# A change to a kernel

A Trainium2 kernel in raw Bass. Each change is traced through the code before it is run; then its result is given, and at the end why.

## The inputs

From the reference program:

~~~python
kernel_name = 'mk_conv_preact_d1_conv_nchw256_ec19a6'
_drawn_inputs = setup_inputs
def setup_inputs(seed: int = 0):
    np.random.seed(seed)
    _w = jnp.asarray
    def _rec_inputs():
        import jax
        import jax.numpy as jnp
        _gk = jax.random.key(seed)
        x = -0.0002422 + 1 * jax.random.normal(jax.random.fold_in(_gk, 1), (16, 256, 80, 80), jnp.float32)
        return x
    x = _rec_inputs()
    def _L0_conv_setup():
        import jax, jax.numpy as jnp
        import numpy as np
        NUM_HEADS = 8
        key = jax.random.key(seed)
        ks = jax.random.split(key, 6)
        B, C, H, W = (16, 256, 80, 80)
        N = H * W
        x = jax.random.normal(ks[0], (B, C, H, W), dtype=jnp.float32)
        qkv_w = jax.random.normal(ks[1], (3 * C, C), dtype=jnp.float32) * C ** (-0.5)
        qkv_b = jax.random.normal(ks[2], (3 * C,), dtype=jnp.float32) * 0.02
        pos_enc = jax.random.normal(ks[3], (1, N, C), dtype=jnp.float32) * 0.02
        proj_w = jax.random.normal(ks[4], (C, C), dtype=jnp.float32) * C ** (-0.5)
        proj_b = jax.random.normal(ks[5], (C,), dtype=jnp.float32) * 0.02
        return {'x': x, 'qkv_w': qkv_w, 'qkv_b': qkv_b, 'pos_enc': pos_enc, 'proj_w': proj_w, 'proj_b': proj_b}
    _L0_conv_all = _L0_conv_setup()
    _L0_conv_in = {k: v for k, v in _L0_conv_all.items() if k in ('qkv_w', 'qkv_b', 'pos_enc', 'proj_w', 'proj_b', )}
    del _L0_conv_all
    return {
        "x": x,
        "L0_conv_qkv_w": _L0_conv_in["qkv_w"],
        "L0_conv_qkv_b": _L0_conv_in["qkv_b"],
        "L0_conv_pos_enc": _L0_conv_in["pos_enc"],
        "L0_conv_proj_w": _L0_conv_in["proj_w"],
        "L0_conv_proj_b": _L0_conv_in["proj_b"],
    }
def setup_inputs(seed=0):
    import zlib
    import numpy as np
    out = dict(_drawn_inputs(seed))
    spreads = {}
    factors = {'L0_conv_pos_enc': 8.0, 'L0_conv_proj_b': 2.705}
    for name, (base, spread) in spreads.items():
        noise = np.random.default_rng([zlib.crc32(name.encode()), seed]).standard_normal(out[name].shape)
        drawn = base * np.exp(spread * noise) if base else spread * noise
        out[name] = jnp.asarray(drawn.astype(out[name].dtype))
    for name, factor in factors.items():
        out[name] = (out[name] * factor).astype(out[name].dtype)
    return out
~~~

## The kernel

This version passes the check below. Parts that the changes do not touch are left out, as marked.

~~~python
from contextlib import ExitStack
import numpy as np
import concourse.bass as bass
from concourse import mybir
B, C, H, W = 16, 256, 80, 80
N = H * W
HEADS = 8
HD = C // HEADS
P = 128
CC = C // P
GROUP = C // 32
BLK = 512
HALF = BLK // 2
TILES = HALF // P
NBLK = 1 + N // BLK
LAST = NBLK - 1
NHB = N // HALF
HPC = P // HD
GRP1 = 16
QSLOTS = 13
WIN = 12
GN_EPS = 1e-5
Z_EPS = 1e-6
def build(nc, x, wqk_d, wv_d, pw_d, bq_d, bk_d, bv_d, pb_d, pos, ident_d, gavg_d, hmask_d, bmask_d, esel_d, posb_d, y):
    F32 = mybir.dt.float32
    F32R = mybir.dt.float32r
    ALU = mybir.AluOpType
    ACT = mybir.ActivationFunctionType
    AX = mybir.AxisListType
    ctx = ExitStack()
    with ctx:
        def sb(name, shape, dt=F32):
            return ctx.enter_context(nc.sbuf_tensor(name, shape, dt))
        def ps(name, shape):
            return ctx.enter_context(nc.psum_tensor(name, shape, F32))
        def sem(name):
            return ctx.enter_context(nc.semaphore(name))
# ... lines 38 to 53 left out
        uhl = sb("uhl", [P, 2, CC, BLK], F32R)
        wqk = sb("wqk", [P, 2, CC, 2 * C], F32R)
        wv = sb("wv", [P, CC, C])
        pw = sb("pw", [P, CC, C])
# ... lines 58 to 61 left out
        mt = sb("mt", [P, CC, C])
        kvm = sb("kvm", [P, CC, P])
        swin = sb("swin", [P, CC, WIN + 32])
        ident = sb("ident", [P, P])
        gavg = sb("gavg", [P, P])
        hmask = sb("hmask", [P, HPC])
        consts = sb("consts", [P, 3])
        ones, zeps, halves3 = consts[:, 0:1], consts[:, 1:2], consts[:, 2:3]
        biases = sb("biases", [P, 3, CC])
        bq, bv, pb = (biases[:, i, :] for i in range(3))
        ksc = sb("ksc", [P, CC])
        stats = sb("stats", [P, CC, NBLK, 6])
        mv = sb("mv", [P, CC, 2])
        landing = sb("landing", [P, 1])
        gmean = sb("gmean", [P, CC])
        gdev = sb("gdev", [P, CC])
        gvar = sb("gvar", [P, CC])
        gtmp = sb("gtmp", [P, CC])
        grs = sb("grs", [P, CC])
        rstd = sb("rstd", [P, CC])
        nbias = sb("nbias", [P, CC])
        banks8 = ps("banks8", [P, 8, BLK])
        psG = banks8[:, 0:2, :]
        psX = banks8[:, 2:5, :]
        psT = banks8[:, 5, :]
        psK = banks8[:, 6:8, :]
        pairs = (psK, banks8[:, 4:6, :])
        zd = nc.dram_tensor("z_rows", (2, P, BLK), F32, kind="Internal").ap()
        zd_tail = nc.dram_tensor("z_tail_rows", (HPC * CC, HALF), F32, kind="Internal").ap()
        g_loaded = sem("g_loaded")
        w_loaded = sem("w_loaded")
        late_loaded = sem("late_loaded")
        x_last = [sem(f"x_last{i}") for i in range(8)]
        y_last = [sem(f"y_last{i}") for i in range(8)]
        z_last = [sem(f"z_last{i}") for i in range(5)]
        x_first = [sem(f"x_first{i}") for i in range(4)]
        xs_landed = [sem(f"xs_landed{i}") for i in range(3)]
        xa_landed = [sem(f"xa_landed{i}") for i in range(3)]
        xr_landed = [sem(f"xr_landed{i}") for i in range(4)]
        y_stored = [sem(f"y_stored{i}") for i in range(4)]
        pos_landed = [sem(f"pos_landed{i}") for i in range(3)]
        pos_stored = [sem(f"pos_stored{i}") for i in range(3)]
        pos_added = sem("pos_added")
        w_high = sem("w_high")
        xh_first = sem("xh_first")
        xn_half = sem("xn_half")
        warm_ready = sem("warm_ready")
        w_low = sem("w_low")
        bvm_ready = sem("bvm_ready")
        bpb_done = sem("bpb_done")
        setup_done = sem("setup_done")
        first_stats = sem("first_stats")
        stats_done = sem("stats_done")
        gn_step = sem("gn_step")
        gn_mean = sem("gn_mean")
        gn_var = sem("gn_var")
        gn_spread = sem("gn_spread")
        gn_sqrt = sem("gn_sqrt")
        gn_newton = sem("gn_newton")
        gn_ready = sem("gn_ready")
        xn_ready = sem("xn_ready")
        xh_ready = sem("xh_ready")
# ... lines 124 to 160 left out
        out_ready = sem("out_ready")
        def by_head(flat):
            return flat.rearrange("p (g h d) -> p g d h", h=HPC, d=HD)
        def by_part(flat):
            return flat.rearrange("p (g d h) -> p g d h", h=HPC, d=HD)
        pos_raw = xr[:, 1:3].rearrange("p s c n -> p (s c) n")
        wqk_raw = xr[:, 0]
# ... lines 168 to 175 left out
        def in_bank(bank):
            return bank.rearrange("p (c n) -> p c n", c=CC)
        def size(t):
            return HALF if t == LAST else BLK
        def tokens(t):
            return bass.ds(t * BLK, size(t))
        def x_part(b, t):
            return x[b, :, :, tokens(t)].rearrange("c p n -> p c n")
        def halves(t):
            return (2 * t,) if t == LAST else (2 * t, 2 * t + 1)
        def tail_or(tail, ring, t, slots):
            return tail if t == LAST else ring[:, t % slots]
        def xs_of(t):
            return tail_or(xs_tail[:], xs, t, 2)
        def xa_of(t):
            return tail_or(xa_tail[:], xa, t, 2)
        def xr_of(t):
            return tail_or(xr_tail[:], xr, t, 3)
# ... lines 194 to 197 left out
        def last_slot(t):
            return 7 if t == LAST else t % 7
        def last_no(t):
            return 16 if t == LAST else 16 * (t // 7 + 1)
        def res_of(n, t):
            return last_of(t) if n == B - 1 else xr_of(t)
        def hl_of(t):
            return tail_or(hl_tail[:], hl, t, 4)
        def q_of(n, t):
            if (n, t) == (B - 1, LAST - 1):
                return posb[:, 0:CC]
            return q_tail[:, n % 2] if t == LAST else q[:, ((NBLK - 1) * n + t) % QSLOTS]
        def q_gone(n, t):
            return (n - 2, LAST) if t == LAST else divmod((NBLK - 1) * n + t - QSLOTS, NBLK - 1)
        def xn_of(n, t):
            return xn[:, (NBLK * n + t) % 2, :, 0:size(t)]
        def par(n, h):
            return (NHB * n + h) % 2
        def zb_of(t):
            return zb[:, t % 2, :, 0:size(t)]
        def half_no(n, h):
            return NHB * n + h + 1
        def blk_no(n, t):
            return NBLK * n + t + 1
        def two_no(n, t, m):
            return CC * (NBLK * n + t) + m + 1
        def landed2(n, t):
            return 16 * (n + 1) if t == LAST else 16 * ((NBLK - 1) // 2 * n + t // 2 + 1)
        def landed3(n, t):
            return 16 * (n + 1) if t == LAST else 16 * ((NBLK - 1) // 3 * n + t // 3 + 1)
        def pos_slot(n, h):
            return (NHB * n + h) % 3
        def pos_no(n, h):
            return 16 * ((NHB * n + h) // 3 + 1)
        def zb_no(n, t):
            return 16 * ((NBLK - 1) // 2 * n + t // 2 + 1)
        def slot2(t):
            return 2 if t == LAST else t % 2
        def slot3(t):
            return 3 if t == LAST else t % 3
        def wait(eng, s, v):
            if v > 0:
                eng.wait_ge(s, v)
        def first(n):
            return n == 0
# ... lines 243 to 256 left out
        def q_at(n, t):
            return (n, t - 2) if t >= 2 else (n - 1, t + NBLK - 2)
        def has_q(n, t):
            return n > 0 or t >= 2
        def stats_at(n, t):
            if first(n):
                plan = ((0, 1), (2, 3), (4, 5), (6,), (7,), (8,), (9,), (10,), (11, 12))
            else:
                plan = ((5,), (), (6,), (), (7,), (8,), (9,), (10, 11), (12,))
            ahead = ((0,), (1, 2), (3,), (4,))
            found = [(n + 1, s) for s in plan[t]] if t < 9 else [(n + 2, s) for s in ahead[t - 9]]
            return [(sn, s) for sn, s in found if sn < B]
        block = ctx.enter_context(nc.Block())
        @block.sync
        def _(sp):
            early = [(wqk_raw, wqk_d.rearrange("c p n -> p c n")), (ident[:], ident_d),
                     (bq[:], bq_d.rearrange("(h d) c -> d h c", h=HPC))]
            late = [(wv[:], wv_d.rearrange("c p n -> p c n")), (pw[:], pw_d.rearrange("c p n -> p c n")), (bmask, bmask_d),
                    (hmask[:], hmask_d.rearrange("(h d) x -> d h x", h=HPC)), (bv[:], bv_d), (pb[:], pb_d)]
            def load_xa(n, t):
                sp.dma_start(xa_of(t), x_part(n, t)).then_inc(xa_landed[slot2(t)], 16)
            def load_xs(n, t):
                sp.dma_start(xs_of(t), x_part(n, t)).then_inc(xs_landed[slot2(t)], 16)
            def load_last(t):
                s = last_slot(t)
                if t in (4, 5, 6):
                    sp.wait_ge(y_stored[t - 4], landed3(B - 2, t + 5))
                elif 7 <= t < LAST:
                    sp.wait_ge(y_last[s], last_no(t) - 16)
                sp.dma_start(last_of(t), x_part(B - 1, t)).then_inc(x_last[s], 16)
            def store_last(t):
# ... lines 288 to 385 left out
            def step(n, t):
                if has_zb(n, t):
                    load_xr(*zb_at(n, t))
                next_pos(n, 2 * t)
                if t != 1 and has_zb(n, t):
                    load_zb(*zb_at(n, t))
                for sn, s in stats_at(n, t):
                    next_xs(sn, s)
                if t == 5 and n + 1 < B:
                    wait(sp, stats_done, NBLK * n)
                    load_xs(n + 1, LAST)
                if n == B - 1 and t == 1:
                    sp.wait_ge(stats_done, NBLK * (B - 1))
                    for i in (0, 1, LAST):
                        load_last(i)
                if t == 1 and not first(n):
                    store_z(n - 1, 0)
                if first(n) and t == 3:
                    load_xa(1, 0)
                    load_xa(1, 1)
                if t == 8 and not first(n):
                    wait(sp, xn_ready, NBLK * n)
                    load_xa(n, LAST)
                if not first(n) and t < LAST:
                    next_xa(n, t + 1)
                elif n + 1 < B and t == LAST:
                    next_xa(n + 1, 0)
                if t < LAST:
                    next_pos(n, 2 * t + 1)
                if has_out(n, t) and (n, t) != (B - 1, LAST):
                    store_y(*out_of(n, t))
                if t == 1 and not first(n):
                    load_zb(n - 1, 0)
                if t == 5 and not first(n):
                    store_z(n - 1, 1)
            def batch(n):
                for t in range(NBLK):
                    step(n, t)
            for t in range(NBLK):
                if t >= 4:
                    sp.wait_ge(x_first[t % 4], 16 * (t // 4))
                sp.dma_start(q_of(0, t), x_part(0, t)).then_inc(x_first[t % 4], 16)
                if t == 3:
                    sp.dma_start(gavg[:], gavg_d).then_inc(g_loaded, 16)
            for dst, src in early:
                sp.dma_start(dst, src).then_inc(w_loaded, 16)
            for i in range(TILES):
                sp.dma_start(bk_b[:, i, :], bk_d.partition_broadcast(P)).then_inc(w_loaded, 16)
            for h in range(4):
                load_raw(h)
            for dst, src in late:
                sp.dma_start(dst, src).then_inc(late_loaded, 16)
            for t in range(2):
                load_xs(1, t)
            for n in range(B):
                if n == 1:
                    sp.wait_ge(setup_done, 1)
                    sp.wait_ge(w_low, 1)
                batch(n)
            load_xr(B - 2, LAST)
# ... lines 446 to 476 left out
        def _(pe):
            mm = nc.tensor.matmul
            def gn_group_mean(n):
                pe.wait_ge(g_loaded, 16)
                if n == 1:
                    pe.wait_ge(setup_done, 1)
                pe.wait_ge(gn_step, 4 * n + 1)
                mm(psX[:, 1, 0:CC], gavg[:], mv[:, :, 0], start=True, stop=True).then_inc(gn_mean, 1)
            def gn_group_var(n):
                pe.wait_ge(gn_spread, n + 1)
                mm(psX[:, 1, 0:CC], gavg[:], gvar[:], start=True, stop=True).then_inc(gn_var, 1)
            def transpose_and_k(n, h):
                t, tok = h // 2, h % 2 * HALF
# ... lines 490 to 500 left out
                if first(n) and h == 0:
                    pe.wait_ge(w_low, 1)
                wait(pe, kr_ready, half_no(n, h) - 2)
                for i in range(TILES):
# ... lines 505 to 594 left out
            def out_step(n, t, u):
                on, ot = out_of(n, t)
                qn, qt = q_at(n, t)
                def bank_free(m):
# ... lines 599 to 602 left out
                    elif ot != LAST:
# ... lines 604 to 606 left out
                        elif ot == 7 and on + 2 < B:
                            pe.wait_ge(gn_step, 4 * (on + 2) + 2)
                        elif ot == 8 and on + 2 < B:
                            pe.wait_ge(gn_step, 4 * (on + 2) + 3)
                output(on, ot, u, psX[:, 0:2], bank_free)
            def step(n, t):
                transpose_and_k(n, 2 * t)
                if t:
                    gram(n, 2 * t - 1)
                elif not first(n):
                    gram(n - 1, NHB - 1)
                if (n, t) == (B - 1, LAST):
                    return
                if has_q(n, t):
                    query_a(n, t)
                if has_out(n, t):
                    out_step(n, t, uhl)
                if t < LAST:
                    transpose_and_k(n, 2 * t + 1)
                    if t == 0 and not first(n):
                        wait(pe, out_ready, two_no(n - 2, LAST - 2, CC - 1))
                        key_sums(n - 1, psX[:, 1])
                    gram(n, 2 * t)
                if has_q(n, t):
                    query_b(n, t)
                if t == 0 and not first(n):
                    kv_product(n - 1, psX[:, 1])
                    pe.wait_ge(q_saved, two_no(*q_at(n, t), 0))
                    denominators(n - 1, 0, psX[:, 2])
                if t == 1 and not first(n):
                    wait(pe, out_ready, two_no(n - 2, LAST - 1, CC - 1))
                    m_product(n - 1, psX[:, 1])
                if t == 2 and not first(n):
                    pe.wait_ge(q_saved, two_no(*q_at(n, t), 0))
                    denominators(n - 1, 1, psX[:, 2])
                if first(n) and t == 6:
                    bias_product()
                if t in (9, 10) and n + 1 < B:
                    if not first(n):
                        on, ot = out_of(n, t)
                        pe.wait_ge(out_ready, two_no(on, ot, CC - 1))
                    if t == 9:
                        gn_group_mean(n + 1)
                    else:
                        gn_group_var(n + 1)
            def batch(n):
                for t in range(NBLK):
                    step(n, t)
# ... lines 655 to 659 left out
            def finish(n):
                q2, q1, q0 = LAST - 2, LAST - 1, LAST
                def free(s, v):
                    return lambda: pe.wait_ge(s, v)
                def out_left(t, u, free0, free1):
                    output(n - 2, t, u, psX[:, 0:2], lambda m: (free0, free1)[m]())
                pe.wait_ge(q_saved, two_no(n - 1, q2 - 1, 0))
                query(n - 1, q2, 0, 2)
                gram(n - 1, NHB - 1)
                pe.wait_ge(q_saved, two_no(n - 1, q2 - 1, 1))
                query(n - 1, q2, 1, 0)
                key_sums(n - 1, psT)
                pe.wait_ge(q_saved, two_no(n - 1, q2, 0))
                query(n - 1, q1, 0, 2)
                pe.wait_ge(kr_ready, NHB * n)
                denominators(n - 1, 0, psK[:, 0, :])
                query_to(n - 1, q1, 1, psK[:, 1, :])
                pe.wait_ge(q_saved, two_no(n - 1, q1, 0))
                for m in range(CC):
                    query_to(n - 1, q0, m, psX[:, 2, m * HALF:(m + 1) * HALF])
                out_left(q2 - 1, uhl, free(q_saved, two_no(n - 1, q2, 1)), free(out_ready, two_no(n - 2, q2 - 2, 1)))
                kv_product(n - 1, psT)
                denominators(n - 1, 1, psK[:, 1, :])
                out_left(q2, hl[:, 0], free(out_ready, two_no(n - 2, q2 - 1, 0)), free(out_ready, two_no(n - 2, q2 - 1, 1)))
                m_product(n - 1, psT)
                out_left(q1, hl[:, 1], free(out_ready, two_no(n - 2, q2, 0)), free(out_ready, two_no(n - 2, q2, 1)))
                out_left(q0, uhl, free(out_ready, two_no(n - 2, q1, 0)), lambda: None)
                for t in range(NBLK):
                    def bank_free(m):
                        if t == 0 and m == 0:
                            pe.wait_ge(gt_ready, n)
                        elif t == 1:
                            pe.wait_ge(out_ready, two_no(n - 2, LAST, 1) if m == 0 else two_no(n - 2, q1, 1))
                        elif t > 1:
                            pe.wait_ge(out_ready, two_no(n - 1, t - 2, m))
                    output(n - 1, t, u_last_of[t % 7], psX[:, 0:2] if t % 2 else psG, bank_free)
            def keep_running(k):
                for _ in range(k):
                    mm(psK[:, 1, 0:C], kvm[:, 0, :], kvm[:].rearrange("p c n -> p (c n)"), start=True, stop=True)
            pe.wait_ge(warm_ready, 1)
            pe.wait_ge(first_stats, NBLK - 3)
            keep_running(5)
            gn_group_mean(0)
            keep_running(2)
            gn_group_var(0)
            keep_running(6)
            pe.wait_ge(w_loaded, 16 * 5)
            for n in range(B):
                batch(n)
            finish(B)
        @block.vector
        def _(dve):
            v = nc.vector
            def gn_channels(n):
                dve.wait_ge(first_stats, NBLK)
                wait(dve, stats_done, NBLK * n)
                v.memset(landing[:], 0.0)
                for c in range(CC):
                    last = v.bn_aggr(mv[:, c, :], stats[:, c, :, :].rearrange("p t s -> p (t s)"))
                last.then_inc(gn_step, 1)
            def gn_offsets(n):
                dve.wait_ge(gn_mean, n + 1)
                dve.wait_ge(gn_step, 4 * n + 1)
                v.tensor_scalar(gmean[:], psX[:, 1, 0:CC], -1.0, None, ALU.mult)
                v.tensor_tensor(gdev[:], mv[:, :, 0], psX[:, 1, 0:CC], ALU.subtract).then_inc(gn_step, 1)
            def gn_variance(n):
                dve.wait_ge(gn_var, n + 1)
                v.tensor_scalar(gvar[:], psX[:, 1, 0:CC], GN_EPS, None, ALU.add)
                v.tensor_scalar(gdev[:], psX[:, 1, 0:CC], GN_EPS, -0.5, ALU.add, ALU.mult).then_inc(gn_step, 1)
            def gn_inverse(n):
                dve.wait_ge(gn_sqrt, n + 1)
                v.reciprocal(grs[:], gtmp[:]).then_inc(gn_step, 1)
            def block_stats(n, t):
                if t == 0:
                    dve.wait_ge(gn_step, 4 * (n - 1) + 1)
                dve.wait_ge(xs_landed[slot2(t)], landed2(n - 1, t))
                for c in range(CC):
                    last = v.bn_stats(stats[:, c, t, :], xs_of(t)[:, c, :])
                last.then_inc(stats_done, 1)
            def x_low_t(n, h):
                hp = par(n, h)
                dve.wait_ge(xth_ready, half_no(n, h))
                v.tensor_tensor(xt[:, hp, 1, :, :].rearrange("p i n -> p (i n)"), psT,
                                xt[:, hp, 0, :, :].rearrange("p i n -> p (i n)"), ALU.subtract).then_inc(xtl_ready, 1)
            def key_add(n, h):
                s = pos_slot(n, h)
                if first(n):
                    dve.wait_ge(pos_added, h + 1)
                else:
                    dve.wait_ge(pos_landed[s], pos_no(n, h) - 16 * len(range(s, NHB, 3)))
                dve.wait_ge(k_done, half_no(n, h))
                v.tensor_tensor(psK[:, par(n, h), :], psK[:, par(n, h), :], posb[:, s, :], ALU.add).then_inc(kt_ready, 1)
            def key_low(n, h):
                hp = par(n, h)
                dve.wait_ge(kh_ready, half_no(n, h))
                v.scalar_tensor_tensor(out=kk[:, hp, :, 1, :], in0=psK[:, hp, :].rearrange("p (i n) -> p i n", i=TILES),
                                       scalar=0.0, in1=kk[:, hp, :, 0, :].bitcast(F32),
                                       op0=ALU.max, op1=ALU.subtract).then_inc(kl_ready, 1)
            def residual(n, t, banks):
                k = size(t)
                if n == B - 1:
                    dve.wait_ge(x_last[last_slot(t)], last_no(t))
                else:
                    dve.wait_ge(xr_landed[slot3(t)], landed3(n, t))
                for m in range(CC):
                    dve.wait_ge(o_done, two_no(n, t, CC - 1 if t == LAST else m))
                    src = banks[:, 0, m * HALF:m * HALF + k] if t == LAST else banks[:, m, 0:k]
                    xs_ = res_of(n, t)[:, m, :]
                    v.scalar_tensor_tensor(out=xs_, in0=src, scalar=pb[:, m:m + 1], in1=xs_,
                                           op0=ALU.add, op1=ALU.add).then_inc(out_ready, 1)
            def g_total(n):
                dve.wait_ge(gl_copied, n + 1)
                v.tensor_tensor(mt[:], psG[:, :, 0:C], mt[:], ALU.add).then_inc(gt_ready, 1)
            def key_scale(n, bank):
                dve.wait_ge(ksum_done, n + 1)
                v.tensor_tensor(swin[:, :, WIN:WIN + CC * HPC].rearrange("p c (h x) -> p c h x", x=CC)[:, :, :, 0], hmask[:].unsqueeze(1).broadcast_to([P, CC, HPC]),
                                bank[:, 0:CC].unsqueeze(2).broadcast_to([P, CC, HPC]),
                                ALU.mult).then_inc(swin_ready, 1)
                v.tensor_copy(ksc[:], bank[:, 0:CC]).then_inc(ksc_ready, 1)
            def kv_masked(n, bank):
                dve.wait_ge(kv_done, n + 1)
                kvt = bank[:, 0:CC * P].rearrange("p (c n) -> p c n", c=CC)
                for h in range(HPC):
                    d = slice(h * HD, (h + 1) * HD)
                    last = v.tensor_copy(kvm[d].rearrange("p c (d h) -> p c d h", h=HPC)[:, :, :, h],
                                         kvt[d].rearrange("p c (d h) -> p c d h", h=HPC)[:, :, :, h])
                last.then_inc(kvm_ready, 1)
            def m_total(n, bank, total):
                dve.wait_ge(m_done, n + 1)
                for c in range(CC):
                    last = v.scalar_tensor_tensor(out=total[:, c, :], in0=bpb[:, c, :], scalar=ksc[:, c:c + 1],
                                                  in1=bank[:, c * C:(c + 1) * C], op0=ALU.mult, op1=ALU.add)
                last.then_inc(m_sum, 1)
            def m_low(n, total):
                dve.wait_ge(mh_ready, n + 1)
                mw = mhl_last if n == B - 1 else mhl
                v.tensor_tensor(mw[:, 1, :, :], total, mw[:, 0, :, :], ALU.subtract).then_inc(ml_ready, 1)
            def invert(n, g, parts=(0, 1)):
                dve.wait_ge(zt_ready, 2 * n + g + 1)
                for i in parts:
                    v.reciprocal(zt[:, g, i * HALF:(i + 1) * HALF], zt[:, g, i * HALF:(i + 1) * HALF]).then_inc(rc_ready, 1)
            def step(n, t):
                junction = not first(n)
                if t == 1 and junction:
                    kv_masked(n - 1, psX[:, 1])
                x_low_t(n, 2 * t)
                key_add(n, 2 * t)
                if t == 1 and junction:
                    invert(n - 1, 0)
                if t == 2 and junction:
                    m_total(n - 1, psX[:, 1], in_bank(psX[:, 1]))
                for sn, s in stats_at(n, t):
                    block_stats(sn, s)
                key_low(n, 2 * t)
                if t == 0 and junction:
                    g_total(n - 1)
                if t == 11 and n + 1 < B:
                    gn_inverse(n + 1)
                if has_out(n, t) and (n, t) != (B - 1, LAST):
                    on, ot = out_of(n, t)
                    residual(on, ot, psX[:, 0:2])
                if t in (3, 4) and junction:
                    invert(n - 1, 1, (t - 3,))
                if t < LAST:
                    x_low_t(n, 2 * t + 1)
                    key_add(n, 2 * t + 1)
                    if t == 0 and junction:
                        key_scale(n - 1, psX[:, 1])
                    if t == 2 and junction:
                        m_low(n - 1, in_bank(psX[:, 1]))
                    key_low(n, 2 * t + 1)
                if n + 1 < B:
                    if t == 8:
                        gn_channels(n + 1)
                    if t == 9:
                        gn_offsets(n + 1)
                    if t == 10:
                        gn_variance(n + 1)
                if first(n):
                    late_setup(t)
            def late_setup(t):
                if t == 2:
                    dve.wait_ge(late_loaded, 16 * 6)
                if t == 5:
                    for c in range(CC):
                        last = v.tensor_scalar(by_part(bvm[:, c, :]), by_head(bmask), bv[:, c:c + 1], None, ALU.mult)
                    last.then_inc(bvm_ready, 1)
                if t == 7:
                    dve.wait_ge(bpb_done, 1)
                    v.tensor_copy(bpb[:].rearrange("p c n -> p (c n)"), psX[:, 1, :]).then_inc(setup_done, 1)
            def batch(n):
                for t in range(NBLK):
                    step(n, t)
            def u_low(n, t):
                dve.wait_ge(uh_ready, blk_no(n, t))
                u = u_last_of[t % 7]
                v.tensor_tensor(u[:, 1, :, 0:size(t)], pairs[t % 2][:, :, 0:size(t)], u[:, 0, :, 0:size(t)],
                                ALU.subtract).then_inc(ul_ready, 1)
            def finish(n):
                key_scale(n - 1, psT)
                g_total(n - 1)
                invert(n - 1, 0)
                residual(n - 2, LAST - 3, psX[:, 0:2])
                kv_masked(n - 1, psT)
                invert(n - 1, 1, (0,))
                residual(n - 2, LAST - 2, psX[:, 0:2])
                m_total(n - 1, psT, mt)
                invert(n - 1, 1, (1,))
                m_low(n - 1, mt[:])
                residual(n - 2, LAST - 1, psX[:, 0:2])
                u_low(n - 1, 0)
                residual(n - 2, LAST, psX[:, 0:2])
                u_low(n - 1, 1)
                for t in range(NBLK):
                    if t + 2 < NBLK:
                        u_low(n - 1, t + 2)
                    residual(n - 1, t, psX[:, 0:2] if t % 2 else psG)
            v.memset(ones, 1.0)
            v.memset(zeps, Z_EPS)
            v.memset(halves3, 1.5)
            v.memset(kvm[:], 0.0).then_inc(warm_ready, 1)
            v.memset(swin[:], 0.0)
            def pos_first(h):
                dve.wait_ge(raw_landed[h], 16)
                v.tensor_tensor(by_part(posb[:, h, :]), by_head(pos_raw[:, h, :]),
                                by_head(bk_b[:].rearrange("p i n -> p (i n)")), ALU.add).then_inc(pos_added, 1)
            def first_x(t):
                dve.wait_ge(x_first[t % 4], 16 * (t // 4 + 1))
                for c in range(CC):
                    last = v.bn_stats(stats[:, c, t, :], q_of(0, t)[:, c, :])
                last.then_inc(first_stats, 1)
            for t in range(NBLK):
                first_x(t)
            gn_channels(0)
            gn_offsets(0)
            gn_variance(0)
            gn_inverse(0)
            pos_first(0)
            for n in range(B):
                batch(n)
            finish(B)
        @block.scalar
        def _(act):
            a = nc.scalar.activation
            def gn_square(n):
                act.wait_ge(gn_step, 4 * n + 2)
                for c in range(CC):
                    last = a(gvar[:, c:c + 1], gdev[:, c:c + 1], ACT.Identity, bias=mv[:, c, 1:2], scale=gdev[:, c:c + 1])
                last.then_inc(gn_spread, 1)
            def gn_root(n):
                act.wait_ge(gn_step, 4 * n + 3)
                a(gtmp[:], gvar[:], ACT.Sqrt).then_inc(gn_sqrt, 1)
            def gn_rstd(n):
                def each(out, src, scale, bias, done):
                    for c in range(CC):
                        k = slice(c, c + 1)
                        if bias is None:
                            last = a(out[:, k], src[:, k], ACT.Identity, scale=scale[:, k])
                        else:
                            last = a(out[:, k], src[:, k], ACT.Identity, bias=bias, scale=scale[:, k])
                    last.then_inc(done, 1)
                act.wait_ge(gn_step, 4 * n + 4)
                each(gtmp, grs, gdev, None, gn_newton)
                act.wait_ge(gn_newton, 3 * n + 1)
                each(gvar, gtmp, grs, halves3, gn_newton)
                act.wait_ge(gn_newton, 3 * n + 2)
                wait(act, xn_ready, NBLK * n)
                each(rstd, gvar, grs, None, gn_newton)
                act.wait_ge(gn_newton, 3 * n + 3)
                each(nbias, gmean, rstd, None, gn_ready)
            def normalise(n, t):
                src = q_of(0, t) if first(n) else xa_of(t)
                if not first(n):
                    act.wait_ge(xa_landed[slot2(t)], landed2(n - 1, t))
                act.wait_ge(gn_ready, n + 1)
                used = NHB * n + (2 * t - 2 if t else -1)
                wait(act, t_done, used)
                wait(act, xl_ready, used)
                for c in range(CC):
                    last = a(xn_of(n, t)[:, c, :], src[:, c, :], ACT.Identity,
                             bias=nbias[:, c:c + 1], scale=rstd[:, c:c + 1])
                last.then_inc(xn_ready, 1)
            def xn_high(n, t):
                if t == LAST:
                    wait(act, q_done, two_no(n - 1, LAST, 1))
                elif t >= 4:
                    act.wait_ge(q_done, two_no(n, t - 4, 1))
                else:
                    wait(act, q_done, two_no(n - 1, t + 8, 1))
                act.wait_ge(xn_ready, blk_no(n, t))
                a(hl_of(t)[:, 0, :, :], xn_of(n, t), ACT.Copy).then_inc(xh_ready, 1)
            def x_high_t(n, h):
                act.wait_ge(t_done, half_no(n, h))
                wait(act, g_done, half_no(n, h) - 2)
                a(xt[:, par(n, h), 0, :, :].rearrange("p i n -> p (i n)"), psT, ACT.Copy).then_inc(xth_ready, 1)
            def key_high(n, h):
                wait(act, g_done, half_no(n, h) - 2)
                act.wait_ge(kt_ready, half_no(n, h))
                a(kk[:, par(n, h), :, 0, :], psK[:, par(n, h), :].rearrange("p (i n) -> p i n", i=TILES),
                  ACT.Relu).then_inc(kh_ready, 1)
            def key_keep(n, h):
                wait(act, ks_done, half_no(n, h) - 2)
                act.wait_ge(kl_ready, half_no(n, h))
                a(kt[:, par(n, h), :], psK[:, par(n, h), :], ACT.Relu).then_inc(kr_ready, 1)
            def save_q(n, t, m, bank):
                save_from(n, t, m, psX[:, bank, 0:size(t)])
# ... lines 966 to 985 left out
                a(mt[:], psG[:, :, C:2 * C], ACT.Copy).then_inc(gl_copied, 1)
            def z_plus(n, g, bank):
                act.wait_ge(den_done, 2 * n + g + 1)
                wait(act, z_stored[g], 16 * n)
                a(zt[:, g, :], bank, ACT.Identity, bias=zeps).then_inc(zt_ready, 1)
            def m_high(n, total):
                act.wait_ge(m_sum, n + 1)
                wait(act, o_done, CC * NBLK * n)
                a(mhl[:, 0, :, :], total, ACT.Copy).then_inc(mh_ready, 1)
            def m_high_last():
                act.wait_ge(m_sum, B)
                act.wait_ge(q_done, two_no(B - 1, LAST, 1))
                a(mhl_last[:, 0, :, :], mt[:], ACT.Copy).then_inc(mh_ready, 1)
            def first_step(t):
                x_high_t(0, 2 * t)
                key_high(0, 2 * t)
                normalise(0, t + 1)
                x_high_t(0, 2 * t + 1)
                key_keep(0, 2 * t)
                xn_high(0, t + 1)
                if has_q(0, t):
                    save_q(*q_at(0, t), 0, 2)
                key_high(0, 2 * t + 1)
                key_keep(0, 2 * t + 1)
                if has_q(0, t):
                    save_q(*q_at(0, t), 1, 0)
                if t == 10:
                    gn_square(1)
                    gn_root(1)
                if t == 11:
                    gn_rstd(1)
            def step(n, t):
                if first(n) and t < LAST:
                    first_step(t)
                    return
                if t in (1, 3) and not first(n):
                    z_plus(n - 1, t // 2, psX[:, 2])
                x_high_t(n, 2 * t)
                if t == 0 and not first(n):
                    g_copy(n - 1)
                if t == LAST and n + 1 < B:
                    normalise(n + 1, 0)
                    xn_high(n + 1, 0)
                key_high(n, 2 * t)
                if has_q(n, t):
                    save_q(*q_at(n, t), 0, 2)
                key_keep(n, 2 * t)
                if (n, t) == (B - 1, LAST):
                    return
                if t < LAST:
                    normalise(n, t + 1)
                    xn_high(n, t + 1)
                if t == 2 and not first(n):
                    m_high(n - 1, in_bank(psX[:, 1]))
                if t < LAST:
                    x_high_t(n, 2 * t + 1)
                if has_u(n, t):
                    u_step(n, t)
                if t == 10 and n + 1 < B:
                    gn_square(n + 1)
                if t == 11 and n + 1 < B:
                    gn_rstd(n + 1)
                if t < LAST:
                    key_high(n, 2 * t + 1)
                    key_keep(n, 2 * t + 1)
                if has_q(n, t):
                    save_q(*q_at(n, t), 1, 0)
                if t == 10 and n + 1 < B:
                    gn_root(n + 1)
            def batch(n):
                for t in range(NBLK):
                    step(n, t)
            def finish(n):
                q2, q1, q0 = LAST - 2, LAST - 1, LAST
                def u_left(t, u, s, v):
                    act.wait_ge(s, v)
                    act.wait_ge(u_ready, blk_no(n - 2, t))
                    a(u[:, 0, :, 0:size(t)], q_of(n - 2, t), ACT.Copy).then_inc(uh_ready, 1)
                def u_last(t):
                    act.wait_ge(u_ready, blk_no(n - 1, t))
                    if t == 0:
                        act.wait_ge(zt_ready, 2 * n)
                    elif t == 1:
                        act.wait_ge(m_sum, n)
                        act.wait_ge(q_saved, two_no(n - 1, q0, 1))
                    else:
                        act.wait_ge(ul_ready, blk_no(n - 1, t - 2))
                    a(pairs[t % 2][:, :, 0:size(t)], q_of(n - 1, t), ACT.Copy)
                    if t == 0:
                        act.wait_ge(q_done, two_no(n - 1, q2, 1))
                    elif t == 1:
                        act.wait_ge(q_done, two_no(n - 1, q1, 1))
                    elif t in (2, 3):
                        act.wait_ge(g_done, NHB * n)
                    elif t < 7:
                        act.wait_ge(o_done, two_no(n - 2, t + 6, 1))
                    else:
                        act.wait_ge(o_done, two_no(n - 1, t - 7, 1))
                    a(u_last_of[t % 7][:, 0, :, 0:size(t)], q_of(n - 1, t), ACT.Copy).then_inc(uh_ready, 1)
                g_copy(n - 1)
                save_q(n - 1, q2, 1, 0)
                save_q(n - 1, q1, 0, 2)
                z_plus(n - 1, 0, psK[:, 0, :])
                save_from(n - 1, q1, 1, psK[:, 1, :])
                act.wait_ge(q_done, two_no(n - 1, q0, 1))
                for m in range(CC):
                    save_from(n - 1, q0, m, psX[:, 2, m * HALF:(m + 1) * HALF])
                u_left(q2, hl[:, 0], q_done, two_no(n - 1, 8, 1))
                u_left(q1, hl[:, 1], q_done, two_no(n - 1, 9, 1))
                z_plus(n - 1, 1, psK[:, 1, :])
                u_left(q0, uhl, o_done, two_no(n - 2, q2 - 1, 1))
                m_high_last()
                for t in range(NBLK):
                    u_last(t)
            gn_square(0)
            act.wait_ge(w_loaded, 16 * 5)
            for c in range(CC):
                last = a(by_part(wqk[:, 0, c, :]), by_head(wqk_raw[:, c, :]), ACT.Copy)
            last.then_inc(w_high, 1)
            gn_root(0)
            gn_rstd(0)
            act.wait_ge(gn_ready, 1)
            for h in halves(0):
                k = slice(h * HALF, (h + 1) * HALF)
                for c in range(CC):
                    last = a(xn_of(0, 0)[:, c, k], q_of(0, 0)[:, c, k], ACT.Identity,
                             bias=nbias[:, c:c + 1], scale=rstd[:, c:c + 1])
                last.then_inc(xn_half if h == 0 else xn_ready, 1)
                act.wait_ge(xn_half if h == 0 else xn_ready, 1)
                high = a(hl_of(0)[:, 0, :, k], xn_of(0, 0)[:, :, k], ACT.Copy)
                high.then_inc(xh_first if h == 0 else xh_ready, 1)
            for n in range(B):
                batch(n)
            finish(B)
        @block.gpsimd
        def _(pool):
            g = nc.gpsimd
            def xn_low(n, t):
                pool.wait_ge(xh_ready, blk_no(n, t))
                for h in halves(t):
                    s = slice(h % 2 * HALF, h % 2 * HALF + HALF)
                    g.tensor_tensor(hl_of(t)[:, 1, :, s], xn_of(n, t)[:, :, s], hl_of(t)[:, 0, :, s],
                                    ALU.subtract).then_inc(xl_ready, 1)
            def key_sum(n, h):
                if h == 0:
                    return
                both = kacc[:].rearrange("p i n -> p (i n)")
                pool.wait_ge(kr_ready, half_no(n, h))
                if h == 1:
                    wait(pool, ksum_done, n)
                    g.tensor_tensor(both, kt[:, 0, :], kt[:, 1, :], ALU.add).then_inc(ks_done, 2)
                else:
                    wait(pool, ks_done, half_no(n, h) - 1)
                    g.tensor_tensor(both, both, kt[:, par(n, h), :], ALU.add).then_inc(ks_done, 1)
                if h == NHB - 1:
                    pool.wait_ge(ks_done, NHB * (n + 1))
                    g.tensor_tensor(kacc[:, 0, :], kacc[:, 0, :], kacc[:, 1, :], ALU.add).then_inc(ks_folded, 1)
            def pos_add(h):
                pool.wait_ge(raw_landed[h % 4], 16 * (h // 4 + 1))
                if h > 2:
                    pool.wait_ge(kt_ready, h - 2)
                    pool.wait_ge(pos_stored[h % 3], pos_no(0, h - 3))
                g.tensor_tensor(by_part(posb[:, pos_slot(0, h), :]), by_head(pos_raw[:, h % 4, :]),
                                by_head(bk_b[:].rearrange("p i n -> p (i n)")), ALU.add).then_inc(pos_added, 1)
            def scale_last(t):
                pool.wait_ge(z_last[t % 5], 16 * (t // 5 + (2 if t == LAST else 1)))
                g.tensor_tensor(q_of(B - 1, t), q_of(B - 1, t), z_places[t % 5][:, :, 0:size(t)], ALU.mult).then_inc(u_ready, 1)
            def scale(n, t):
                if t == LAST:
                    pool.wait_ge(zb_tail_landed, 32 * (n + 1))
                else:
                    pool.wait_ge(zb_landed[t % 2], zb_no(n, t))
                g.tensor_tensor(q_of(n, t), q_of(n, t), zb_of(t), ALU.mult).then_inc(u_ready, 1)
            def u_low(n, t, u):
                pool.wait_ge(uh_ready, blk_no(n, t))
                g.tensor_tensor(u[:, 1, :, 0:size(t)], q_of(n, t), u[:, 0, :, 0:size(t)], ALU.subtract).then_inc(ul_ready, 1)
            def step(n, t):
                if first(n) and t < LAST:
                    pos_add(2 * t + 2)
                    xn_low(0, t + 1)
                    key_sum(0, 2 * t)
                    if t < LAST - 1:
                        pos_add(2 * t + 3)
                    key_sum(0, 2 * t + 1)
                    return
                if has_u(n, t):
                    scale(*u_of(n, t))
                if t == LAST and n + 1 < B:
                    xn_low(n + 1, 0)
                key_sum(n, 2 * t)
                if (n, t) == (B - 1, LAST):
                    return
                if t < LAST:
                    xn_low(n, t + 1)
                if has_u(n, t):
                    u_low(*u_of(n, t), uhl)
                if t < LAST:
                    key_sum(n, 2 * t + 1)
            def batch(n):
                for t in range(NBLK):
                    step(n, t)
            pool.wait_ge(w_high, 1)
            for c in range(CC):
                last = g.tensor_tensor(by_part(wqk[:, 1, c, :]), by_head(wqk_raw[:, c, :]), by_part(wqk[:, 0, c, :]), ALU.subtract)
            last.then_inc(w_low, 1)
            for h in halves(0):
                s = slice(h * HALF, (h + 1) * HALF)
                if h == 0:
                    pool.wait_ge(xh_first, 1)
                else:
                    pool.wait_ge(xh_ready, 1)
                g.tensor_tensor(hl_of(0)[:, 1, :, s], xn_of(0, 0)[:, :, s], hl_of(0)[:, 0, :, s],
                                ALU.subtract).then_inc(xl_ready, 1)
            pool.wait_ge(pos_added, 1)
            pos_add(1)
            for n in range(B):
                batch(n)
            for t in (LAST - 1, LAST):
                scale(B - 2, t)
            for t, u in ((LAST - 2, hl[:, 0]), (LAST - 1, hl[:, 1]), (LAST, uhl)):
# ... lines 1206 to 1208 left out
def kernel(**inputs):
# ... lines 1210 to 1220 left out
    arrays = {
        "x": x.reshape(B, CC, P, N),
        "wqk": np.ascontiguousarray(qkv_w[:2 * C].T).reshape(CC, P, 2 * C),
        "wv": np.ascontiguousarray(qkv_w[2 * C:].T).reshape(CC, P, C),
        "pw": np.ascontiguousarray(proj_w.T).reshape(CC, P, C),
# ... lines 1226 to 1229 left out
        "pos": np.ascontiguousarray(
            np.asarray(inputs["L0_conv_pos_enc"]).reshape(NHB, TILES, P, C).transpose(0, 2, 1, 3)).reshape(NHB, P, TILES * C),
        "ident": np.eye(P, dtype=np.float32),
        "gavg": (chan[:, None] // GROUP == chan[None, :] // GROUP).astype(np.float32) / GROUP,
        "hmask": (chan[:, None] // HD == np.arange(HPC)[None, :]).astype(np.float32),
# ... lines 1235 to 1240 left out
    args = [nc.dram_tensor(name, a.shape, f32, kind="ExternalInput").ap() for name, a in arrays.items()]
    posb = nc.dram_tensor("pos_plus_bk", (NHB, P, TILES * C), f32, kind="Internal").ap()
    y = nc.dram_tensor("y", (B, CC, P, N), f32, kind="ExternalOutput").ap()
# ... lines 1244 to 1247 left out
~~~

## The check

Each version is built for the chip and then run in the instruction-level simulator with its race detector on. The run must end, and the outputs must be finite and agree with the reference within bounds. A version can fail by a data race, a semaphore race, a deadlock, NaN or inf, wrong values, a read of memory that it has not written, or a refusal by the build. The simulator fills memory that was never written with NaN and refuses most reads of bytes that still belong to an earlier tile.

## Change 1, to the kernel above

~~~diff
--- before.py
+++ after.py
@@ -89,7 +89,9 @@
         zd = nc.dram_tensor("z_rows", (2, P, BLK), F32, kind="Internal").ap()
         zd_tail = nc.dram_tensor("z_tail_rows", (HPC * CC, HALF), F32, kind="Internal").ap()
         g_loaded = sem("g_loaded")
+        raw_w_loaded = sem("raw_w_loaded")
         w_loaded = sem("w_loaded")
+        gn_first = sem("gn_first")
         late_loaded = sem("late_loaded")
         x_last = [sem(f"x_last{i}") for i in range(8)]
         y_last = [sem(f"y_last{i}") for i in range(8)]
@@ -269,7 +271,7 @@
         block = ctx.enter_context(nc.Block())
         @block.sync
         def _(sp):
-            early = [(wqk_raw, wqk_d.rearrange("c p n -> p c n")), (ident[:], ident_d),
+            early = [(ident[:], ident_d),
                      (bq[:], bq_d.rearrange("(h d) c -> d h c", h=HPC))]
             late = [(wv[:], wv_d.rearrange("c p n -> p c n")), (pw[:], pw_d.rearrange("c p n -> p c n")), (bmask, bmask_d),
                     (hmask[:], hmask_d.rearrange("(h d) x -> d h x", h=HPC)), (bv[:], bv_d), (pb[:], pb_d)]
@@ -427,6 +429,7 @@
                 sp.dma_start(q_of(0, t), x_part(0, t)).then_inc(x_first[t % 4], 16)
                 if t == 3:
                     sp.dma_start(gavg[:], gavg_d).then_inc(g_loaded, 16)
+            sp.dma_start(wqk_raw, wqk_d.rearrange("c p n -> p c n")).then_inc(raw_w_loaded, 16)
             for dst, src in early:
                 sp.dma_start(dst, src).then_inc(w_loaded, 16)
             for i in range(TILES):
@@ -702,8 +705,8 @@
             gn_group_mean(0)
             keep_running(2)
             gn_group_var(0)
-            keep_running(6)
-            pe.wait_ge(w_loaded, 16 * 5)
+            keep_running(12)
+            pe.wait_ge(w_loaded, 16 * 4)
             for n in range(B):
                 batch(n)
             finish(B)
@@ -722,6 +725,26 @@
                 dve.wait_ge(gn_step, 4 * n + 1)
                 v.tensor_scalar(gmean[:], psX[:, 1, 0:CC], -1.0, None, ALU.mult)
                 v.tensor_tensor(gdev[:], mv[:, :, 0], psX[:, 1, 0:CC], ALU.subtract).then_inc(gn_step, 1)
+            def first_offsets():
+                dve.wait_ge(gn_step, 2)
+                v.tensor_tensor(gtmp[:], gdev[:], gdev[:], ALU.mult).then_inc(gn_first, 1)
+                dve.wait_ge(gn_first, 1)
+                v.tensor_tensor(gvar[:], gtmp[:], mv[:, :, 1], ALU.add).then_inc(gn_spread, 1)
+            def first_rstd():
+                dve.wait_ge(gn_step, 4)
+                v.tensor_tensor(gtmp[:], grs[:], gdev[:], ALU.mult).then_inc(gn_first, 1)
+                dve.wait_ge(gn_first, 2)
+                v.tensor_tensor(gtmp[:], gtmp[:], grs[:], ALU.mult).then_inc(gn_first, 1)
+                dve.wait_ge(gn_first, 3)
+                v.scalar_tensor_tensor(out=rstd[:], in0=gtmp[:], scalar=1.5, in1=grs[:],
+                                       op0=ALU.add, op1=ALU.mult).then_inc(gn_first, 1)
+                dve.wait_ge(gn_first, 4)
+                v.tensor_tensor(nbias[:], gmean[:], rstd[:], ALU.mult).then_inc(gn_ready, 1)
+            def weights_low():
+                dve.wait_ge(w_high, 1)
+                for c in range(CC):
+                    last = v.tensor_tensor(by_part(wqk[:, 1, c, :]), by_head(wqk_raw[:, c, :]), by_part(wqk[:, 0, c, :]), ALU.subtract)
+                last.then_inc(w_low, 1)
             def gn_variance(n):
                 dve.wait_ge(gn_var, n + 1)
                 v.tensor_scalar(gvar[:], psX[:, 1, 0:CC], GN_EPS, None, ALU.add)
@@ -808,9 +831,12 @@
                     invert(n - 1, 0)
                 if t == 2 and junction:
                     m_total(n - 1, psX[:, 1], in_bank(psX[:, 1]))
+                if first(n):
+                    key_low(n, 2 * t)
                 for sn, s in stats_at(n, t):
                     block_stats(sn, s)
-                key_low(n, 2 * t)
+                if not first(n):
+                    key_low(n, 2 * t)
                 if t == 0 and junction:
                     g_total(n - 1)
                 if t == 11 and n + 1 < B:
@@ -877,8 +903,8 @@
             v.memset(ones, 1.0)
             v.memset(zeps, Z_EPS)
             v.memset(halves3, 1.5)
-            v.memset(kvm[:], 0.0).then_inc(warm_ready, 1)
-            v.memset(swin[:], 0.0)
+            v.memset(kvm[:], 0.0)
+            v.memset(swin[:], 0.0).then_inc(warm_ready, 1)
             def pos_first(h):
                 dve.wait_ge(raw_landed[h], 16)
                 v.tensor_tensor(by_part(posb[:, h, :]), by_head(pos_raw[:, h, :]),
@@ -892,8 +918,11 @@
                 first_x(t)
             gn_channels(0)
             gn_offsets(0)
+            first_offsets()
             gn_variance(0)
             gn_inverse(0)
+            first_rstd()
+            weights_low()
             pos_first(0)
             for n in range(B):
                 batch(n)
@@ -920,12 +949,12 @@
                     last.then_inc(done, 1)
                 act.wait_ge(gn_step, 4 * n + 4)
                 each(gtmp, grs, gdev, None, gn_newton)
-                act.wait_ge(gn_newton, 3 * n + 1)
+                act.wait_ge(gn_newton, 3 * (n - 1) + 1)
                 each(gvar, gtmp, grs, halves3, gn_newton)
-                act.wait_ge(gn_newton, 3 * n + 2)
+                act.wait_ge(gn_newton, 3 * (n - 1) + 2)
                 wait(act, xn_ready, NBLK * n)
                 each(rstd, gvar, grs, None, gn_newton)
-                act.wait_ge(gn_newton, 3 * n + 3)
+                act.wait_ge(gn_newton, 3 * (n - 1) + 3)
                 each(nbias, gmean, rstd, None, gn_ready)
             def normalise(n, t):
                 src = q_of(0, t) if first(n) else xa_of(t)
@@ -998,8 +1027,10 @@
                 a(mhl_last[:, 0, :, :], mt[:], ACT.Copy).then_inc(mh_ready, 1)
             def first_step(t):
                 x_high_t(0, 2 * t)
+                normalise(0, t + 1)
                 key_high(0, 2 * t)
-                normalise(0, t + 1)
+                if t == 10:
+                    gn_square(1)
                 x_high_t(0, 2 * t + 1)
                 key_keep(0, 2 * t)
                 xn_high(0, t + 1)
@@ -1010,7 +1041,6 @@
                 if has_q(0, t):
                     save_q(*q_at(0, t), 1, 0)
                 if t == 10:
-                    gn_square(1)
                     gn_root(1)
                 if t == 11:
                     gn_rstd(1)
@@ -1097,13 +1127,13 @@
                 m_high_last()
                 for t in range(NBLK):
                     u_last(t)
-            gn_square(0)
-            act.wait_ge(w_loaded, 16 * 5)
+            act.wait_ge(warm_ready, 1)
+            a(gtmp[:, 0:1], ones, ACT.Sqrt)
+            act.wait_ge(raw_w_loaded, 16)
             for c in range(CC):
                 last = a(by_part(wqk[:, 0, c, :]), by_head(wqk_raw[:, c, :]), ACT.Copy)
             last.then_inc(w_high, 1)
             gn_root(0)
-            gn_rstd(0)
             act.wait_ge(gn_ready, 1)
             for h in halves(0):
                 k = slice(h * HALF, (h + 1) * HALF)
@@ -1184,10 +1214,6 @@
             def batch(n):
                 for t in range(NBLK):
                     step(n, t)
-            pool.wait_ge(w_high, 1)
-            for c in range(CC):
-                last = g.tensor_tensor(by_part(wqk[:, 1, c, :]), by_head(wqk_raw[:, c, :]), by_part(wqk[:, 0, c, :]), ALU.subtract)
-            last.then_inc(w_low, 1)
             for h in halves(0):
                 s = slice(h * HALF, (h + 1) * HALF)
                 if h == 0:
~~~

### Trace

1. The hunks in order:
- Semaphores: `raw_w_loaded` and `gn_first` are added.
- `early`: the `wqk_raw` load leaves the list.
- Start of sync: the `wqk_raw` load now increments `raw_w_loaded` by 16, ahead of the `w_loaded` loads.
- PE preamble: `keep_running(12)` on `psK[:, 1]`; the `w_loaded` target becomes 64.
- DVE: new `first_offsets`, `first_rstd` and `weights_low` touch `gtmp`, `gvar`, `rstd`, `nbias` and `wqk[:, 1]`.
- DVE step: for batch 0, `key_low` moves ahead of `block_stats`.
- DVE preamble: `warm_ready` moves from the `kvm` memset to the `swin` memset.
- DVE preamble: the three new helpers are called.
- ACT `gn_rstd`: `gn_newton` targets shift by 3.
- ACT `first_step`: `normalise` and `gn_square(1)` move earlier.
- ACT preamble: `gn_square(0)` and `gn_rstd(0)` go; a warm-up Sqrt writes `gtmp[:, 0:1]`; the wait becomes `raw_w_loaded` 16.
- Pool preamble: the wait on `w_high` and the low-weight subtract go.

2. Weight-load counts. `early` now holds `ident` and `bq`, plus TILES = 256/128 = 2 loads of `bk_b`: four increments of 16, so 64 is reachable and is the full count. `raw_w_loaded` gets one load, 16. ACT reads `wqk_raw` after it. Both counts agree.

3. Semaphore values for batch 0. `gn_channels(0)` gives `gn_step` 1, `gn_offsets` 2, `gn_variance` 3, `gn_inverse` 4. `first_offsets` waits 2 and `first_rstd` waits 4, each already issued on the same queue. `gn_first` climbs 1, 2, 3, 4 with waits 1, 2, 3, 4 between dependent operations. `gn_spread` reaches 1 from DVE, which meets PE's `pe.wait_ge(gn_spread, n + 1)`; ACT's `gn_square(1)` later makes it 2. `gn_ready` becomes 1 from `first_rstd`, and ACT waits for it before later incrementing to 2. No hang here.

4. `gn_newton`. Batch 0 adds nothing now, so for n = 1 the waits are 1, 2, 3; for n = 2 they are 4, 5, 6; for n = 15 they are 43, 44, 45. Each batch from 1 on adds three. The targets match.

5. Arithmetic. `gdev` squared plus `mv[:, :, 1]` is what `gn_square` computed. After `gn_variance`, `gdev` is -0.5(var+eps). `first_rstd` forms grs·gdev·grs, adds 1.5 and multiplies by grs: the same Newton step as `each(...)`. `nbias` is `gmean` (already negated) times `rstd`. Values are right if the ordering holds.

6. Who touches `gtmp` at the start? ACT: `act.wait_ge(warm_ready, 1)` then `a(gtmp[:, 0:1], ones, ACT.Sqrt)`, with no `then_inc`. DVE: `v.tensor_tensor(gtmp[:], gdev[:], gdev[:], ALU.mult)` in `first_offsets`, then a read of `gtmp[:]` into `gvar`. Both cover column 0 on all 128 partitions. Is ACT's write ordered before DVE's write? DVE's waits before that point are `x_first`, `first_stats` 13 (its own), `gn_mean` 1, `gn_step` 1 and 2 (its own). `gn_mean` comes from PE, whose waits are `warm_ready`, `first_stats`, `g_loaded` and `gn_step`. None comes from ACT.

7. The opposite direction: could DVE's write come before ACT's by a wait? ACT's only wait before the Sqrt is `warm_ready` 1, which precedes all of `first_x`. ACT's first signal that DVE waits for afterwards is `gn_sqrt` (in `gn_inverse`), which comes after both the write and the read of `gtmp` in `first_offsets`. So neither order is enforced. The Trainium architecture page states that engines run in parallel and synchronize only through semaphores. This is an unordered write/write and write/read pair on `gtmp[:, 0:1]`, present on every schedule. A late Sqrt would leave 1.0 in place of the squared deviation.

8. `bk_b`. Previously ACT's `w_loaded` 80 preceded `gn_root(0)`, hence `gn_sqrt`, hence DVE's `pos_first(0)`. That wait is gone from ACT. `pos_first` now waits only `raw_landed[0]` 16 and reads `bk_b`. PE's wait on `w_loaded` 64 stands after `gn_group_var(0)`, and nothing PE signals after it is waited for by DVE before `pos_first(0)`. `load_raw` is left out, so a wait inside it is not visible. The Trainium skill's DMA page says completion is not FIFO per issuing engine. On the printed lines, this is a second doubtful pair, DMA write against DVE read.

9. `weights_low` reads `wqk_raw` and `wqk[:, 0]` after `w_high`, which ACT raises after `raw_w_loaded`. PE still waits for `w_low` at half 0, and sync waits for it before batch 1. Operands start at partition 0 in SBUF, legal for DVE. Pool loses `w_high` but its first read waits on `xh_first`, raised by ACT later. This closes.

10. `warm_ready` on the `swin` memset: the increment comes from a later DVE instruction than the `kvm` and `ones` memsets on a strict FIFO queue. PE's twelve warm matmuls write `psK[:, 1]`, and the first real use of that bank by PE comes later on PE's own queue.

11. Moved orders in batch 0. `normalise(0, t + 1)` at t = 0 waits for 0 counts; at t = 5 for `t_done` 10 and `xl_ready` 10, produced by blocks 0 to 4; at t = 11 for 22. It does not need the `key_high` behind it. `gn_square(1)` at t = 10 waits `gn_step` 6, raised by DVE at the end of t = 9, needing PE's t = 9 mean and ACT's t = 9 keys, all earlier. `key_low` ahead of `block_stats` only needs `kh_ready`. No cycle found.

12. Weighing. The count changes and reorders hold. The `gtmp` warm-up write is unordered with `first_offsets` whatever the timing, and it is met in the preamble before the `bk_b` read, whose cover depends partly on a left-out helper. Values could well be right if the Sqrt finishes early, yet the detector judges order. The forecast is a data race, on `gtmp` first.

Verdict before the run: it fails with a data race (chance of passing: 7 in 100).

### Result

The version failed with a data race.

~~~text
RaceCondition: Single-core race (core 0)
WRITE(gtmp) without proper synchronization with prior op WRITE(gtmp) which is Activation instruction #1, but this WRITE is only synchronized with Activation instructions through #0.
Prior Instruction I-27639 : ACT Activation wait:S[warm_ready]>=1 out=[dt.float32@gtmp_set:[[2, 128], [1, 1]]] in=[dt.float32@consts_set:[[3, 128], [1, 1]], 0, 1, 0] func=ActivationFunctionType.Sqrt 
Current Instruction I-22582 : DVE TensorTensor wait:S[gn_step]>=2 out=[dt.float32@gtmp_set:[[2, 128], [1, 2]]] in=[dt.float32@gdev_set:[[2, 128], [1, 2]], dt.float32@gdev_set:[[2, 128], [1, 2]]] op=AluOpType.mult  update:S[gn_first]++1
~~~

## Trying a fix

Steps 6 and 7 found it: I-27639 is the warm-up Sqrt, Activation #1, and I-22582 is the multiply in `first_offsets`, covered only through #0. Step 8's `bk_b` read likely races too. A repair needs another target for the Sqrt and a `w_loaded` wait in `pos_first`.

~~~diff
--- before.py
+++ after.py
@@ -907,4 +907,5 @@
             v.memset(swin[:], 0.0).then_inc(warm_ready, 1)
             def pos_first(h):
+                dve.wait_ge(w_loaded, 16 * 4)
                 dve.wait_ge(raw_landed[h], 16)
                 v.tensor_tensor(by_part(posb[:, h, :]), by_head(pos_raw[:, h, :]),
@@ -1129,5 +1130,5 @@
                     u_last(t)
             act.wait_ge(warm_ready, 1)
-            a(gtmp[:, 0:1], ones, ACT.Sqrt)
+            a(rstd[:, 0:1], ones, ACT.Sqrt)
             act.wait_ge(raw_w_loaded, 16)
             for c in range(CC):
~~~

DVE first writes `rstd` in `first_rstd`, after `gn_sqrt` from a later ACT instruction, so the warm-up is ordered before it. The count 64 is the full `w_loaded` total, and its loads wait for nothing from DVE. `pos_added` carries that order to Pool's `bk_b` read. Other handovers of `gvar`, `gtmp`, `gn_spread` and `gn_ready` trace as ordered. The remaining risk is a dependence in a left-out line. Chance of passing: 87 in 100.

The patched version passed the check.

The run confirms that the patched version is ordered in the simulator; it was not run on a chip. Moving the Sqrt to `rstd[:, 0:1]` cures the reported race, and the warm-up stays. The `w_loaded` wait rests on a guess at the left-out `load_raw`: the text before the patch says that a repair "needs" it, but the printed lines do not show that, and no run tested that hunk alone. It also holds `pos_first(0)` for the `ident` and `bq` loads, which share the count with `bk_b` and which it does not read.

## Why change 1 failed

The rule comes from the Trainium skill's architecture page: engines synchronize only through semaphores. ACT's wait on `warm_ready` takes an increment that DVE makes before both writes, so it puts neither write ahead of the other.

In the passing kernel `gtmp` was first written by ACT's own `gn_root(0)`, and DVE touched it only after `gn_sqrt`.

On a chip nothing holds the Sqrt before DVE's product. If it landed between product and sum, 1.0 would replace a squared deviation; how often is not run.

The trace in hindsight. Steps 6 and 7 decided it. Step 8's second doubt, `bk_b` read by `pos_first` without the old `w_loaded` cover, rested on the left-out `load_raw`. The patched version adds a `w_loaded` wait there. Whether `load_raw` covers that read is not shown, and for a chip the need for the wait stays open. The recounted values hold: `w_loaded` 64, `gn_newton` 43 to 45 for n = 15, `gn_step` 6 for `gn_square(1)`.

To carry over. When a warm-up instruction gets a scratch output, and other work on that buffer moves to another engine in the same change, check that a semaphore raised after the warm-up is waited for before the other engine's first access to that buffer.
